# A change to a kernel

A Trainium2 kernel in raw Bass. Each change is traced through the code before it is run; then its result is given, and at the end why.

## The inputs

From the reference program:

~~~python
kernel_name = 'mk_xattn_ffn_d1_seqx_r8_38d9ca'
~~~

The reference program's inputs, by name, type and shape:

~~~text
x: float32 [8, 256, 256]
ctx_2048: float32 [8, 1601, 256]
L0_xattn_W_fc: float32 [256, 256]
L0_xattn_b_fc: float32 [256]
L0_xattn_W_q: float32 [256, 256]
L0_xattn_b_q: float32 [256]
L0_xattn_W_k: float32 [256, 256]
L0_xattn_b_k: float32 [256]
L0_xattn_W_v: float32 [256, 256, 1, 1]
L0_xattn_b_v: float32 [256]
L0_ffn_gate_w: float32 [256, 8]
L0_ffn_base_gate_up: float32 [256, 1024]
L0_ffn_base_down: float32 [512, 256]
L0_ffn_expert_gate_up: float32 [8, 256, 1024]
L0_ffn_expert_down: float32 [8, 512, 256]
~~~

## The kernel

This version passes the check below. Parts that the changes do not touch are left out, as marked.

~~~python
from contextlib import ExitStack
import concourse.bass as bass
from concourse import mybir
F32 = mybir.dt.float32
F32R = mybir.dt.float32r
I32 = mybir.dt.int32
U32 = mybir.dt.uint32
ALU = mybir.AluOpType
ACT = mybir.ActivationFunctionType
AX = mybir.AxisListType
P = 128
B = 8
NQ = 256
NK = 1601
D = 256
KC = D // P
H = 16
DH = D // H
PAIRS = H // 2
EPS = 1e-5
QT = NQ // P
KT = -(-NK // P)
GROUPS = 4
GP = PAIRS // GROUPS
GQ = 2 * GP * QT
PHASES = B * GROUPS
VS = DH + 1
GV = 2 * GP * VS
VW = GV + 32 - VS
CHUNKS = [(0, 384, 0), (384, 384, 0), (768, 384, 0), (1151, 450, 1)]
CW = max(w for _, w, _ in CHUNKS)
CP = -(-CW // 8) * 8
CT = 4
VALUE_STORES = 2 * len(CHUNKS) + 1
# ... lines 35 to 40 stand in the diff
    last = KT if c == len(CHUNKS) - 1 else 3 * c + 3
# ... lines 42 to 57 stand in the diff
LENT_FROM = PHASES - GROUPS - 1
ROWS_AT = [(LENT_FROM, 10), (LENT_FROM + 1, 4), (LENT_FROM + 1, 10), (LENT_FROM + 2, 4), (LENT_FROM + 2, 10),
           (LENT_FROM + 3, 4), (LENT_FROM + 3, 10)]
EXTRA = {at: ("rows", b) for b, at in enumerate(ROWS_AT)}
ORDER = [x for step in STEP for x in step]
AHEAD = ORDER[ORDER.index("tm"):].count("S")
def phase_items():
    items, n = [], AHEAD
    for step in STEP:
        row = []
        for text in step:
# ... lines 69 to 71 left out
            if kind == "S":
# ... lines 73 to 79 left out
NO_BANK = ("chi", "fhi", "xchi", "V", "prev", "accout", "stat", "norm")
def active(b, g, kind):
    p = GROUPS * b + g
    if kind in ("f", "chi", "fhi"):
# ... lines 84 to 86 left out
    if kind in ("S1", "tm"):
# ... lines 88 to 92 left out
    if kind in ("stat", "norm"):
        return b > 0
    if kind in ("out", "prev", "accout"):
        return p > 0
    return True
def items_of(b, g, s):
    items = [(kind, arg) for at, kind, arg in ITEMS[s] if at in (None, g) and active(b, g, kind)]
    if (GROUPS * b + g, s) in EXTRA:
        at = [kind in ("V", "prev") for kind, _ in items].index(True)
        items.insert(at, EXTRA[GROUPS * b + g, s])
    return items
PRE = [("chi", 0, 0), ("f", 0, 0), ("f", 0, 1), ("xturn", 0, 0), ("xturn", 0, 1), ("xchi", 0, 0), ("chi", 1, 0),
       ("fhi", 0, 0), ("xfc", 0, 0), ("f", 1, 0), ("f", 1, 1), ("chi", 2, 0), ("xp", 0, 0),
       ("p", 0, 0), ("p", 0, 1), ("v", 0, 0), ("v", 0, 1), ("fhi", 1, 0), ("xres", 0, 0),
       ("f", 2, 0), ("f", 2, 1), ("chi", 3, 0), ("p", 1, 0), ("p", 1, 1), ("v", 1, 0), ("v", 1, 1), ("fhi", 2, 0),
       ("f", 3, 0), ("f", 3, 1), ("chi", 4, 0), ("p", 2, 0), ("p", 2, 1), ("v", 2, 0), ("v", 2, 1), ("fhi", 3, 0)]
PRE += [("f", 4, 0), ("S", 0, 0), ("f", 4, 1), ("chi", 5, 0), ("S", 0, 1), ("p", 3, 0), ("S", 0, 2), ("p", 3, 1),
        ("S", 0, 3), ("v", 3, 0), ("S", 0, 4), ("v", 3, 1), ("fhi", 4, 0), ("S", 0, 5), ("S", 0, 6), ("S", 0, 7)]
PRE += [("f", 5, 0), ("S", 0, 8), ("f", 5, 1), ("S", 0, 9), ("p", 4, 0), ("S", 0, 10), ("p", 4, 1), ("S", 0, 11),
        ("v", 4, 0), ("S", 0, 12), ("v", 4, 1), ("fhi", 5, 0), ("S", 0, 13), ("S", 0, 14), ("S", 0, 15)]
# ... lines 113 to 117 left out
        self.n, self.later, self.bank = n, later, n % BANKS
# ... lines 119 to 152 left out
def attention(nc, t, k, x, ctx_t, x1, rows_at, gate_w, gate_up, down, w_at, slot_x, sums):
    parts_at = nc.dram_tensor("parts_at", [B, 2, D, NK], F32).ap()
    q_at = nc.dram_tensor("q_at", [B, 2, D, NQ], F32).ap()
    v_at = nc.dram_tensor("v_at", [B, P, KT, H * VS], F32).ap()
    with ExitStack() as ctx:
        def sb(name, shape, dt):
            return ctx.enter_context(nc.sbuf_tensor(name, shape, dt))
        def sem(name):
            return ctx.enter_context(nc.semaphore(name))
        raw, chi, clo, fc, fhi, flo, parts = t.raw, t.chi, t.clo, t.fc, t.fhi, t.flo, t.parts
# ... lines 163 to 167 left out
        prob = t.prob
# ... lines 169 to 173 left out
        mrow = sb("mrow", [GQ, P], F32R)
        st = [ctx.enter_context(nc.psum_tensor(f"st{i}", [P, 4 * NQ], F32)) for i in range(2)]
        acc = ctx.enter_context(nc.psum_tensor("acc", [P, 512], F32))
        side = [ctx.enter_context(nc.psum_tensor(f"side{i}", [P, 512], F32)) for i in range(BANKS)]
        side_full = sem("side_full")
# ... lines 179 to 187 left out
        first_in = [sem(f"first_in{c}") for c in range(len(CHUNKS))]
        kst_in = [sem(f"kst_in{g}") for g in range(GROUPS)]
        qst_in = [sem(f"qst_in{g}") for g in range(GROUPS)]
        v_in = [sem(f"v_in{g}") for g in range(GROUPS)]
        row_in = sem("row_in")
# ... lines 193 to 224 left out
        w_hi_done = sem("w_hi_done")
        w_lo_done = sem("w_lo_done")
        first_stats = sem("first_stats")
# ... lines 228 to 234 stand in the diff
        rest_stats = sem("rest_stats")
        rest_var = sem("rest_var")
        rest_rstd = sem("rest_rstd")
        def known(value):
            return not (isinstance(value, int) and value <= 0)
        def after(eng, s, value):
            if known(value):
                eng.wait_ge(s, value)
        def unit_full(eng, u):
            eng.wait_ge(side_full, u.full())
        def unit_out(eng, u):
            eng.wait_ge(side_free[u.bank], u.out())
        def bank_free(eng, u):
            after(eng, side_free[u.bank], u.free())
        def pe_turn_x(pe, u, b, k):
            pe.wait_ge(xn_done, QT * b + QT)
            bank_free(pe, u)
            for q in range(QT):
                mm = pe.transpose(side[u.bank][:, q * P:(q + 1) * P], xn[:, q, k * P:(k + 1) * P], t.ident[:, :])
            mm.then_inc(side_full, 1)
        def pe_fc_x(pe, u, b):
            pe.wait_ge(xlo_done, b + 1)
            bank_free(pe, u)
            for m in range(KC):
                i = 0
                for k in range(KC):
                    for wt, mov in ((t.whi, xhi), (t.whi, xlo), (t.wlo, xhi)):
                        mm = pe.matmul(side[u.bank][:, m * NQ:(m + 1) * NQ], wt[:, 0, k, m * P:(m + 1) * P],
                                       mov[:, k, :], start=(i == 0), stop=(i == 3 * KC - 1))
                        i += 1
            mm.then_inc(side_full, 1)
        def pe_proj_x(pe, u, u_fc):
            unit_out(pe, u_fc)
            bank_free(pe, u)
            for m in range(KC):
                for k in range(KC):
                    mm = pe.matmul(side[u.bank][:, m * NQ:(m + 1) * NQ], t.wq[:, k, m * P:(m + 1) * P], xfc[:, k, :],
                                   start=(k == 0), stop=(k == KC - 1))
            mm.then_inc(side_full, 1)
        def pe_resid_x(pe, u):
            bank_free(pe, u)
            for q in range(QT):
                for k in range(KC):
                    mm = pe.transpose(side[u.bank][:, q * D + k * P:q * D + (k + 1) * P],
                                      xfc[:, k, q * P:(q + 1) * P], t.ident[:, :])
            mm.then_inc(side_full, 1)
        def pe_half(pe, u, c, m, wi, hi, lo):
# ... lines 282 to 284 left out
            for k in range(KC):
                for wt, mov in ((t.whi, hi), (t.whi, lo), (t.wlo, hi)):
                    mm = pe.matmul(side[u.bank][:, 0:w], wt[:, wi, k, m * P:(m + 1) * P], mov[:, k, 0:w],
                                   start=(i == 0), stop=(i == 3 * KC - 1))
                    i += 1
            mm.then_inc(side_full, 1)
        def pe_fc(pe, u, q, c, m):
            pe.wait_ge(lo_c, q + 1)
            pe_half(pe, u, c, m, 0, chi, clo)
        def pe_proj(pe, u, q, c, m):
            pe.wait_ge(lo_f, q + 1)
            pe_half(pe, u, c, m, 1, fhi, flo)
        def pe_val(pe, u, q, c, i):
            pe.wait_ge(lo_f, q + 1)
            bank_free(pe, u)
            for j, (_, o, rows) in enumerate(chunk_tiles(c)[2 * i:2 * i + 2]):
                n = 0
                for k in range(KC):
                    for a, wt in ((fhi, t.whi), (fhi, t.wlo), (flo, t.whi)):
                        mm = pe.matmul(side[u.bank][0:rows, j * D:(j + 1) * D], a[:, k, o:o + rows], wt[:, 2, k, :],
                                       start=(n == 0), stop=(n == 3 * KC - 1))
# ... lines 306 to 320 stand in the diff
            pe.transpose(side[u.bank][0:GQ, 0:P], mxr[:, :], t.ident[:, :]).then_inc(side_full, 1)
        def pe_out(pe, u, p):
            pe.wait_ge(acc_out, p + 1)
            bank_free(pe, u)
            for q in range(QT):
                mm = pe.transpose(side[u.bank][:, q * P:(q + 1) * P], accsb[:, q * P:(q + 1) * P], t.ident[:, :])
# ... lines 327 to 339 stand in the diff
            pe.wait_ge(exp_done, KT * p + kt + 1)
            if kt == 0:
                pe.wait_ge(v_in[g], 32 * (b + 1))
                after(pe, acc_out, p)
            for j in range(4):
                mm = pe.matmul(acc[32 * j:32 * j + 32, 0:NQ], t.v[0:rows, g, kt, VS * j:VS * j + 32],
                               prob[0:rows, kt, j * NQ:(j + 1) * NQ], start=(kt == 0), stop=(kt == KT - 1))
            mm.then_inc(pv_done, 1)
        def pe_turn_rows(pe, u, b):
            pe.wait_ge(again_in, 16 * (b + 1))
            bank_free(pe, u)
            for q in range(QT):
                for c in range(KC):
                    mm = pe.transpose(side[u.bank][:, c * NQ + q * P:c * NQ + (q + 1) * P],
                                      k.again[:, q, c * P:(c + 1) * P], t.ident[:, :])
            mm.then_inc(side_full, 1)
        def pe_turn_last(pe, u):
            pe.wait_ge(rows_done, QT * B)
            bank_free(pe, u)
            for q in range(QT):
                for c in range(KC):
                    mm = pe.transpose(side[u.bank][:, c * NQ + q * P:c * NQ + (q + 1) * P],
                                      xn[:, q, c * P:(c + 1) * P], t.ident[:, :])
            mm.then_inc(side_full, 1)
        def pe_gate(pe, u, b, u_turn=None):
# ... lines 365 to 370 left out
            gate_products(pe, k, side[u.bank], b).then_inc(side_full, 1)
        def act_turned_rows(act, u, b):
            unit_full(act, u)
            after(act, rows_lo, b)
            turned = side[u.bank][:, :].rearrange("p (c n) -> p c n", c=KC)
            act.activation(k.xh[:, :, b * NQ:(b + 1) * NQ], turned, ACT.Copy)
            act.activation(k.xt[:, :, :], turned, ACT.Copy).then_inc(side_free[u.bank], 1)
        def act_turned_last(act, u):
            unit_full(act, u)
            act.activation(k.xh[:, :, N - NQ:N], side[u.bank][:, :].rearrange("p (c n) -> p c n", c=KC), ACT.Copy)\
# ... lines 381 to 384 left out
        def act_gate(act, u, b):
            unit_full(act, u)
            act.activation(k.lt[:, b * NQ:(b + 1) * NQ], side[u.bank][0:E, 0:NQ], ACT.Copy)\
               .then_inc(side_free[u.bank], 1)
        def act_exp(act, p, g, s):
            rows = key_rows(s)
            act.wait_ge(st_full, KT * p + s + 1)
            after(act, pv_done, KT * (p - 1) + s + 1)
            act.activation(prob[0:rows, s, :], st[(KT * g + s) % 2][0:rows, :], ACT.Exp,
                           scale=float(DH) ** -0.5).then_inc(exp_done, 1)
        def act_turned_x(act, u, b, k):
            unit_full(act, u)
            after(act, xlo_done, b)
            act.activation(xr[:, k, :], side[u.bank][:, 0:NQ], ACT.Copy).then_inc(side_free[u.bank], 1)
# ... lines 399 to 402 left out
        def act_fc_x(act, u):
            unit_full(act, u)
            for m in range(KC):
                op = act.activation(xfc[:, m, :], side[u.bank][:, m * NQ:(m + 1) * NQ], ACT.Relu,
                                    bias=t.bias[:, 0, m:m + 1])
            op.then_inc(side_free[u.bank], 1)
        def act_proj_x(act, u, b):
            unit_full(act, u)
            after(act, q_out, 16 * b)
            for m in range(KC):
                op = act.activation(xparts[:, 0, m, :], side[u.bank][:, m * NQ:(m + 1) * NQ], ACT.Identity,
                                    bias=t.bias[:, 1, m:m + 1])
            op.then_inc(xphi_done, 1)
        def act_chunk_high(act, q, c):
            w = CHUNKS[c][1]
            act.wait_ge(raw_in, 16 * (q + 1))
            act.activation(chi[:, :, 0:w], raw[:, :, 0:w], ACT.Copy).then_inc(hi_c, 1)
        def act_fc(act, u, q, c, m):
            w = CHUNKS[c][1]
            unit_full(act, u)
            after(act, lo_f, q)
            act.activation(fc[:, m, 0:w], side[u.bank][:, 0:w], ACT.Relu, bias=t.bias[:, 0, m:m + 1])\
               .then_inc(side_free[u.bank], 1)
        def act_fc_high(act, u_fc, c):
# ... lines 427 to 429 left out
            act.activation(fhi[:, :, 0:w], fc[:, :, 0:w], ACT.Copy).then_inc(hi_f, 1)
        def act_proj(act, u, q, c, m):
            w = CHUNKS[c][1]
            unit_full(act, u)
            after(act, parts_out, 32 * q)
            act.activation(parts[:, 0, m, 0:w], side[u.bank][:, 0:w], ACT.Identity, bias=t.bias[:, 2, m:m + 1])\
               .then_inc(phi_done, 1)
        def act_val(act, u, b, c, i):
            tiles = chunk_tiles(c)[2 * i:2 * i + 2]
            unit_full(act, u)
            after(act, v_out, 16 * (VALUE_STORES * b + 2 * c))
            same = len(tiles) == 2 and tiles[1][2] == P
            for j, k in [(0, 2)] if same else [(j, 1) for j in range(len(tiles))]:
                rows = tiles[j][2]
                dst = vst[0:rows, 2 * i + j:2 * i + j + k, :].rearrange("p k (h s) -> p k h s", s=VS)
                op = act.activation(dst[:, :, :, 0:DH], side[u.bank][0:rows, j * D:(j + k) * D]
                                    .rearrange("p (k h s) -> p k h s", k=k, s=DH), ACT.Copy)
# ... lines 447 to 453 stand in the diff
            dve.wait_ge(x1_ready, GROUPS * (b + 1))
            for q in range(QT):
                dve.bn_stats(t.stats[:, q, :], res[:, q, :]).then_inc(ln_done, 1)
# ... lines 457 to 470 left out
        def dve_low_last(dve, u):
            dve.wait_ge(last_hi, 1)
            dve.tensor_tensor(k.xl[:, :, N - NQ:N], side[u.bank][:, :].rearrange("p (c n) -> p c n", c=KC),
                              k.xh[:, :, N - NQ:N].bitcast(F32), ALU.subtract).then_inc(side_free[u.bank], 1)
        def dve_normalise_x(dve, b):
            dve.wait_ge(xin_in, 16 * (b + 1))
            after(dve, rows_out, 16 * (b - 2))
# ... lines 478 to 480 left out
        def dve_proj_x(dve, u, b):
            dve.wait_ge(xphi_done, b + 1)
            for m in range(KC):
                op = dve.scalar_tensor_tensor(xparts[:, 1, m, :], in0=side[u.bank][:, m * NQ:(m + 1) * NQ],
# ... lines 485 to 487 left out
        def dve_resid_x(dve, u, b):
            unit_full(dve, u)
            after(dve, res_in, b)
            dve.tensor_tensor(resx[:, :, :], side[u.bank][:, :].rearrange("p (q d) -> p q d", q=QT), xin[:, :, :],
                              ALU.add).then_inc(side_free[u.bank], 1)
        def dve_proj(dve, u, q, c, m):
            w = CHUNKS[c][1]
            dve.wait_ge(phi_done, KC * q + m + 1)
            dve.scalar_tensor_tensor(parts[:, 1, m, 0:w], in0=side[u.bank][:, 0:w], scalar=t.bias[:, 2, m:m + 1],
                                     in1=parts[:, 0, m, 0:w].bitcast(F32), op0=ALU.add, op1=ALU.subtract)\
               .then_inc(side_free[u.bank], 1)
        def dve_score(dve, u, p, n):
            r, hq = divmod(n, GQ)
            if n == 0:
                after(dve, mx_done, p - 1)
            unit_full(dve, u)
            dve.tensor_reduce(mx[:, p % 2, hq, r:r + 1], side[u.bank][:, 0:RANGES[r][1]], AX.X, ALU.max)\
# ... lines 505 to 509 left out
        def dve_acc_out(dve, p):
            dve.wait_ge(pv_done, KT * (p + 1))
            after(dve, x1_ready, p)
            dve.tensor_copy(accsb[:, :], acc[:, 0:NQ]).then_inc(acc_out, 1)
        def dve_out(dve, u, p, b, g):
            unit_full(dve, u)
            o = side[u.bank][:, 0:NQ].rearrange("p (q j s) -> p q j s", q=QT, s=32)
            dve.reciprocal(rec[:, :, :], o[:, :, :, DH]).then_inc(rec_done, 1)
# ... lines 518 to 574 left out
        def sp_load_piece(sp, p):
            e, i = weight_piece(p)
            after(sp, piece_out, 32 * p)
# ... lines 578 to 590 left out
        def sp_lent_free(sp):
            b, g = divmod(LENT_FROM - 1, GROUPS)
            unit_full(sp, body_unit(b, b, g, "S1", SCORES - 1))
            sp.wait_ge(exp_done, KT * (LENT_FROM - 1) + 8)
# ... lines 595 to 608 left out
        def sp_store_keys(sp, u, b, c, m):
            o, w, lead = CHUNKS[c]
            unit_out(sp, u)
            sp.dma_start(parts_at[b][:, m * P:(m + 1) * P, o + lead:o + w].rearrange("q p n -> p q n"),
                         parts[:, :, m, lead:w].bitcast(F32)).then_inc(parts_out, 16)
        def sp_store_queries(sp, u, b):
            unit_out(sp, u)
            sp.dma_start(q_at[b].rearrange("q (k p) n -> p (q k) n", p=P),
                         xparts[:, :, :, :].rearrange("p q k n -> p (q k) n").bitcast(F32)).then_inc(q_out, 16)
        def sp_store_values(sp, u_val, b, c):
# ... lines 619 to 622 left out
            for i, (kt, _, rows) in enumerate(tiles[2:]):
                sp.dma_start(v_at[b][0:rows, kt, :], vst[0:rows, 2 + i, :]).then_inc(v_out, 16)
        def rows_of(at, b, part):
            return at[b][part].rearrange("(a r) n -> r a n", r=32)
        def sp_load_queries(sp, b, g):
            if g == 0:
                sp.wait_ge(q_out, 16 * (b + 1))
# ... lines 630 to 643 stand in the diff
            sp_load_keys(sp, b, g, 0, NK, kst_in[g])
            sp_load_queries(sp, b, g)
        def sp_load_values(sp, b, g):
            if g == 0:
                sp.wait_ge(v_out, 16 * VALUE_STORES * (b + 1))
            cols = slice(GV * g, GV * (g + 1))
            rows = key_rows(KT - 1)
            sp.dma_start(t.v[0:rows, g, KT - 1, 0:GV], v_at[b][0:rows, KT - 1, cols]).then_inc(v_in[g], 16)
# ... lines 652 to 659 stand in the diff
        def behind(b, g, n):
            return (b + (g + n) // GROUPS, (g + n) % GROUPS)
        def before(b, g):
            return (b, g - 1) if g else (b - 1, GROUPS - 1)
# ... lines 664 to 666 left out
        def resid_unit(b, at):
            if at == 0:
                return before_unit(("xres", 0, 0))
            return body_unit(b - 1, at - 1, 1, "xres", 0) if isinstance(b, int) else                 Unit(BODY_AT[1, 1, "xres", 0] - UNITS, b - 1)
        def last_scores(units):
            return list({u.bank: u for u in units}.values())
        def pre_scores(p):
            return last_scores([before_unit(u) for u in PRE if u[0] == "S" and u[1] == p])
        def body_scores(b, at, g):
            return last_scores([body_unit(b, at, g, "S1", n) for n in range(AHEAD, SCORES)])
        def rows_of_phase(p):
            return [(s, EXTRA[p, s][1]) for s in range(KT) if EXTRA.get((p, s), ("", 0))[0] == "rows"]
        def rows_unit(b):
            p = [p for (p, s), item in EXTRA.items() if item == ("rows", b)][0]
            at, g = divmod(p, GROUPS)
            return body_unit(at, at, g, "rows", b)
        with nc.Block() as block:
            @block.sync
            def _(sp):
                tokens = x.rearrange("b (t p) d -> p (b t) d", p=P)
                w = CHUNKS[0][1]
                sp.dma_start(raw[:, :, 0:w], ctx_t[0].rearrange("(k p) n -> p k n", p=P)[:, :, 0:w]).then_inc(raw_in, 16)
                for i in range(3):
                    sp.dma_start(t.wraw[:, i, :, :], t.weights[i].rearrange("(c p) n -> p c n", p=P))\
                      .then_inc(w_in[i], 16)
# ... lines 692 to 703 stand in the diff
                    for m in range(KC):
                        sp_store_keys(sp, before_unit(("p", q, m)), b, c, m)
                    sp_store_values(sp, [before_unit(("v", q, i)) for i in range(2)], b, c)
                    if q + 3 < FIRST_CHUNKS + 2:
                        sp_load_chunk(sp, q + 3, *divmod(q + 3, len(CHUNKS)))
                    if b == 0:
                        o, w, lead = CHUNKS[c]
                        sp.wait_ge(parts_out, 32 * (q + 1))
                        for g in range(2):
                            sp_load_keys(sp, 0, g, o + lead, o + w, first_in[c])
# ... lines 714 to 717 left out
                sp_load_x(sp, 1, before_unit(("xres", 0, 0)))
                sp_max_row(sp, before_unit(("tm", 0, 0)), 0)
                def body(b, at):
                    for g in range(GROUPS):
# ... lines 722 to 732 left out
                        if g == 2 and at + 2 < B:
                            sp_load_x(sp, b + 2, body_unit(b, at, 1, "xres", 0))
# ... lines 735 to 751 left out
                        if g == 1 and at + 1 < B:
                            sp_store_queries(sp, body_unit(b, at, g, "xp", 0), b + 1)
                        if last + 1 < PHASES:
                            sp_max_row(sp, body_unit(b, at, g, "tm", 0), behind(b, g, 1)[1])
# ... lines 756 to 825 left out
            def _(act):
# ... lines 827 to 831 left out
                for kind, q, arg in PRE:
# ... lines 833 to 841 left out
                    elif kind == "chi":
# ... lines 843 to 850 left out
                    elif kind == "fhi":
# ... lines 852 to 856 left out
                    elif kind == "tm":
                        act_max_row(act, before_unit((kind, q, arg)), 0)
                act.wait_ge(rest_var, 1)
                def body(b, at):
                    for g in range(GROUPS):
                        p = GROUPS * b + g
                        for s in range(KT):
                            act_exp(act, p, g, s)
                            for kind, arg in items_of(at, g, s):
                                if kind == "xchi":
                                    act_high_x(act, [body_unit(b, at, g, "xturn", k) for k in range(KC)])
                                elif kind == "chi":
                                    act_chunk_high(act, p + 6, behind(b, g, 6)[1])
                                elif kind == "fhi":
                                    act_fc_high(act, [body_unit(b, at, g, "f", m) for m in range(KC)],
                                                behind(b, g, 6)[1])
                                elif kind == "xturn":
# ... lines 874 to 876 left out
                                elif kind == "xp":
# ... lines 878 to 884 left out
                                elif kind == "tm":
                                    act_max_row(act, body_unit(b, at, g, kind, arg), p + 1)
                                elif kind == "rows":
# ... lines 888 to 892 left out
                    act_gate(act, Unit(AT_END + 1 + b), b)
                act_turned_last(act, Unit(AT_END + B))
                act_gate(act, Unit(AT_END + B + 1), B - 1)
# ... lines 896 to 902 stand in the diff
                        done[0] += 1
                        op.then_inc(s, 1)
                        if wait:
# ... lines 906 to 919 left out
                for kind, q, arg in PRE:
                    if kind == "xp":
                        dve_proj_x(dve, before_unit((kind, q, arg)), 0)
                    elif kind == "xres":
# ... lines 924 to 926 left out
                    elif kind == "S":
# ... lines 928 to 931 left out
                def body(b, at):
                    for g in range(GROUPS):
# ... lines 934 to 936 left out
                        for s in range(KT):
                            for kind, arg in items_of(at, g, s):
                                if kind == "xp":
                                    dve_proj_x(dve, body_unit(b, at, g, kind, arg), b + 1)
                                elif kind == "xres":
# ... lines 942 to 948 left out
                                elif kind == "accout":
# ... lines 950 to 954 left out
                                elif kind == "norm":
                                    dve_normalise_rows(dve, b - 1, body_unit(b, at, 0, "xturn", 1) if at + 1 < B
# ... lines 957 to 964 left out
            def _(pe):
                for kind, q, arg in PRE:
                    c = q % len(CHUNKS)
                    if kind == "xturn":
# ... lines 969 to 972 left out
                    elif kind == "xp":
                        pe_proj_x(pe, before_unit((kind, q, arg)), before_unit(("xfc", 0, 0)))
                    elif kind == "xres":
# ... lines 976 to 984 left out
                    elif kind == "v":
                        pe_val(pe, before_unit((kind, q, arg)), q, c, arg)
                    elif kind == "S":
# ... lines 988 to 1000 stand in the diff
                        p = GROUPS * b + g
                        for s in range(KT):
                            pe_transposed_scores(pe, p, g, s)
                            for kind, arg in items_of(at, g, s):
                                if kind == "V":
                                    pe_values(pe, p, b, g, arg)
                                elif kind == "prev":
                                    pe_values(pe, p - 1, *before(b, g), arg)
                                elif kind == "xturn":
# ... lines 1010 to 1012 left out
                                elif kind == "xp":
                                    pe_proj_x(pe, body_unit(b, at, g, kind, arg), body_unit(b, at, 0, "xfc", 0))
                                elif kind == "xres":
# ... lines 1016 to 1027 left out
                                elif kind == "tm":
# ... lines 1029 to 1031 left out
                                elif kind == "rows":
                                    pe_turn_rows(pe, body_unit(b, at, g, kind, arg), arg)
                batches(pe, body)
                for kt in range(8, KT):
                    pe_values(pe, PHASES - 1, B - 1, GROUPS - 1, kt)
# ... lines 1037 to 1041 left out
I = 512
E = 8
TOP = 2
FT = I // P
N = B * NQ
T = N // P
TW = 512
# ... lines 1049 to 1062 left out
SLOT_TILES = (TOP * N + E * (P - 1)) // P
XG = 4
YG = 5
ROW = D + 2
# ... lines 1067 to 1073 left out
def gate_products(pe, k, bank, b):
    i = 0
    for c in range(KC):
        for w, a in ((k.gwh, k.xh), (k.gwl, k.xh), (k.gwh, k.xl)):
            mm = pe.matmul(bank[0:E, 0:NQ], w[:, c, :], a[:, c, b * NQ:(b + 1) * NQ], start=(i == 0),
# ... lines 1079 to 1084 left out
def ffn(nc, ident, both, x1, rows_at, w_at, slot_x, acc, out):
    with ExitStack() as ctx:
        def sb(name, shape, dt=F32):
            return ctx.enter_context(nc.sbuf_tensor(name, shape, dt))
        def sem(name):
            return ctx.enter_context(nc.semaphore(name))
        def bank(name):
            return ctx.enter_context(nc.psum_tensor(name, [P, 512], F32))
        xh, xl, wb, lt = both.xh, both.xl, both.wb, both.lt
        with ExitStack() as lent:
            def lend(name, shape, dt=F32):
                return lent.enter_context(nc.sbuf_tensor(name, shape, dt))
            lend("shared", [P, LENT])
            y = lend("y", [P, T, D])
            rows = lend("rows", [P, T, ROW])
# ... lines 1100 to 1111 left out
        below, ones = [ranking[:, 2 + i, 0:P] for i in range(2)]
# ... lines 1113 to 1127 left out
        tiles = [sb(f"tiles{i}", [P, E]) for i in range(2)]
# ... lines 1129 to 1137 left out
        rows_of = sb("rows_of", [P, SLOT_TILES], U32)
        pg = [bank(f"pg{i}") for i in range(2)]
        pu = [bank(f"pu{i}") for i in range(2)]
        py = [bank(f"py{i}") for i in range(4)]
# ... lines 1142 to 1182 left out
        def after(eng, s, value):
            if value > 0:
                eng.wait_ge(s, value)
# ... lines 1186 to 1213 left out
        with nc.Block() as block:
            @block.sync
            def _(sp):
# ... lines 1217 to 1219 left out
                sp.dma_start(rows[:, :, 0:D], rows_at[:, :, :]).then_inc(rows_in, 16)
# ... lines 1221 to 1250 left out
            def _(pool):
# ... lines 1252 to 1269 left out
                pool.tensor_copy(rows[:, :, D + 1:D + 2].bitcast(U32), goal[:, :].unsqueeze(2)).then_inc(rows_ready, 1)
                pool.wait_ge(routed, 1)
                for k in range(TOP):
                    for half in range(2):
# ... lines 1274 to 1277 left out
                        for i in some:
                            pool.indirect_dma_start(
                                out=slot_x, out_offset=bass.IndirectOffsetOnAxis(ap=slots[:, i, k:k + 1], axis=0),
                                in_=rows[:, i, :], in_offset=None).then_inc(rows_out[half], 16)
# ... lines 1282 to 1292 left out
            def _(dve):
# ... lines 1294 to 1381 left out
                def product(n):
                    dve.wait_ge(sg_done, n + 1)
                    dve.wait_ge(up_full, n + 1)
                    after(dve, hg_turned, n)
                    dve.tensor_tensor(hg[:, :], sg[:, :], pu[0][:, :], ALU.mult).then_inc(hg_done, 1)
                def scaled(n):
                    dve.wait_ge(yg_full, n + 1)
                    dve.tensor_copy(rows_of[:, n:n + 1], xg[:, n % XG, D + 1:D + 2].bitcast(U32)).then_inc(yg_row, 1)
                    after(dve, yg_out, 16 * (n - YG + 1))
# ... lines 1391 to 1403 left out
            def _(act):
                def shared_high(c, f):
                    n = FT * c + f
                    act.wait_ge(mul_done, n + 1)
                    after(act, y_full, TQ * c)
# ... lines 1409 to 1416 left out
                def turn_x(n):
                    act.wait_ge(xg_turned, n + 1)
                    after(act, up_full, n - 1)
                    act.activation(xgh[n % 2][:, :, :], py[2][:, 0:D].rearrange("p (k q) -> p k q", k=KC), ACT.Copy)\
                       .then_inc(xgh_done, 1)
                for c in range(TC):
                    for f in range(FT):
                        n = FT * c + f
                        act.wait_ge(g_full, n + 1)
                        after(act, mul_done, n - 1)
                        act.activation(sil[f % 2][:, :], pg[f % 2][:, :], ACT.Silu).then_inc(sil_done, 1)
                        if n < POOL_N:
                            act.activation(up_copy[f % 2][:, :], pu[f % 2][:, :], ACT.Copy).then_inc(up_copied, 1)
                        if f == 1 and 0 < c <= POOL_TC:
                            copy_y(c - 1)
# ... lines 1432 to 1440 stand in the diff
                    act.activation(hgh[:, :, :], pu[1][:, :].rearrange("p (f q) -> p f q", f=FT), ACT.Copy)\
                       .then_inc(hgh_done, 1)
                for n in range(SLOT_TILES):
                    act.wait_ge(gate_full, n + 1)
                    after(act, hg_done, n)
# ... lines 1446 to 1448 left out
                    if n + 1 < SLOT_TILES:
                        turn_x(n + 1)
# ... lines 1451 to 1459 left out
            def _(pe):
                def counts():
# ... lines 1462 to 1465 left out
                    pe.matmul(py[3][:, T * E:2 * T * E].rearrange("p (e t) -> p e t", t=T), ones,
                              sel[:, :, :].rearrange("p t e -> p e t"), start=True, stop=True)\
                      .then_inc(count_full, 1)
                def gate_up(c, f, load=None):
                    n, loaded = FT * c + f, None
                    after(pe, mul_done, n - 1)
                    for dst, o in ((pg[f % 2], f * P), (pu[f % 2], I + f * P)):
                        i = 0
                        for a, part in ((xh, 0), (xh, WE), (xl, 0)):
                            for ck in range(KC):
                                at = part + ck * 2 * I + o
                                mm = pe.matmul(dst[:, :], wb[:, at:at + P], a[:, ck, c * TW:(c + 1) * TW],
# ... lines 1478 to 1483 left out
                    mm.then_inc(g_full, 1)
                    return loaded
                def down(c):
                    pe.wait_ge(hl_done, FT * (c + 1))
                    for q in range(TQ):
# ... lines 1489 to 1491 left out
                        after(pe, y_copied if n - 4 < TQ * POOL_TC else y_done, n - 3)
                        i = 0
                        for a, part in ((hh, 0), (hh, WE), (hl, 0)):
                            for f in range(FT):
                                at = part + WD + f * D
                                mm = pe.matmul(py[q][:, 0:D], a[:, f, q * P:(q + 1) * P], wb[:, at:at + D],
                                               start=(i == 0), stop=(i == 3 * FT - 1))
                                i += 1
                        mm.then_inc(y_full, 1)
                def last_results(q, blocks):
                    i = 0
                    for f in blocks:
                        for a, part in ((hh, 0), (hh, WE), (hl, 0)):
                            at = part + WD + f * D
                            mm = pe.matmul(last_y[q][:, 0:D], a[:, f, q * P:(q + 1) * P], wb[:, at:at + D],
# ... lines 1507 to 1520 left out
                def turn_x(n):
                    pe.wait_ge(xg_in[n % XG], 16 * (n // XG + 1))
                    after(pe, xgl_done, n)
                    for ck in range(KC):
                        mm = pe.transpose(py[2][:, ck * P:(ck + 1) * P], xg[:, n % XG, ck * P:(ck + 1) * P], ident[:, :])
                    mm.then_inc(xg_turned, 1)
                def turn_h(n):
                    pe.wait_ge(hg_done, n + 1)
                    after(pe, hgl_done, n)
                    for f in range(FT):
                        mm = pe.transpose(pu[1][:, f * P:(f + 1) * P], hg[:, f * P:(f + 1) * P], ident[:, :])
                    mm.then_inc(hg_turned, 1)
# ... lines 1533 to 1536 left out
                def up_half(n, w, dst, o, full, load):
                    i, loaded = 0, None
                    for a, part in ((xgh, 0), (xgh, WE), (xgl, 0)):
                        for ck in range(KC):
                            mm = pe.matmul(dst[:, :], a[n % 2][:, ck, :],
# ... lines 1542 to 1546 left out
                    mm.then_inc(full, 1)
                    return loaded
                def down_half(n, w):
                    pe.wait_ge(hgl_done, n + 1)
                    after(pe, yg_done, n)
                    i = 0
                    for a, part in ((hgh, 0), (hgh, WE), (hgl, 0)):
                        for f in range(FT):
                            mm = pe.matmul(py[1][:, 0:D], a[:, f, :],
                                           wall[:, bass.ds(w * W2 + part + WD + f * D, D)],
                                           start=(i == 0), stop=(i == 3 * FT - 1))
                            i += 1
                    mm.then_inc(yg_full, 1)
                for i in range(T):
                    mm = pe.transpose(py[2][:, i * E:(i + 1) * E], lt[:, i * P:(i + 1) * P], ident[0:E, 0:E])
                mm.then_inc(lt_turned, 1)
# ... lines 1563 to 1574 left out
                for n in range(SLOT_TILES):
                    pe.wait_ge(xgl_done, n + 1)
                    after(pe, sg_done, n - 1)
# ... lines 1578 to 1586 left out
                    if n + 1 < SLOT_TILES:
                        turn_x(n + 1)
# ... lines 1589 to 1596 left out
    pass
def attend(nc, t, k, x, ctx_t, w_fc, b_fc, w_q, b_q, w_k, b_k, w_v, b_v, x1, rows_at, gate_w, gate_up, down, w_at,
           slot_x, acc):
    with ExitStack() as ctx:
# ... lines 1601 to 1607 stand in the diff
        t.bias_in = [b_fc, b_q, b_k]
        t.bv = sb("bv", [P, D], F32)
        t.ident = k.ident
        t.stats = sb("stats", [P, B * QT, 6], F32)
# ... lines 1612 to 1614 left out
        lent = t.prob[:, :, :].rearrange("p k n -> p (k n)")
# ... lines 1616 to 1618 left out
        t.ones = lent[0:PAIRS, o + 3 * KC * D:o + 3 * KC * D + NK]
# ... lines 1620 to 1624 left out
def program(nc, x, ctx_t, w_fc, b_fc, w_q, b_q, w_k, b_k, w_v, b_v, gate_w, gate_up, down, out):
    x1 = nc.dram_tensor("x1", [B, NQ, D], F32).ap()
# ... lines 1627 to 1631 left out
    with ExitStack() as ctx:
        def sb(name, shape, dt=F32):
            return ctx.enter_context(nc.sbuf_tensor(name, shape, dt))
# ... lines 1635 to 1640 left out
        with ExitStack() as place:
            def first(name, shape, dt=F32):
                return place.enter_context(nc.sbuf_tensor(name, shape, dt))
            t.raw = first("raw", [P, KC, CP])
            t.chi = first("chi", [P, KC, CP], F32R)
            t.clo = first("clo", [P, KC, CP], F32R)
            t.fc = first("fc", [P, KC, CP])
            t.fhi = first("fhi", [P, KC, CP], F32R)
# ... lines 1649 to 1652 left out
            t.xr = first("xr", [P, KC, NQ])
            t.xhi = first("xhi", [P, KC, NQ], F32R)
            t.xlo = first("xlo", [P, KC, NQ], F32R)
            t.xfc = first("xfc", [P, KC, NQ])
            t.xparts = first("xparts", [P, 2, KC, NQ], F32R)
# ... lines 1658 to 1663 left out
        with ExitStack() as place:
            def then(name, shape, dt=F32):
                return place.enter_context(nc.sbuf_tensor(name, shape, dt))
# ... lines 1667 to 1700 left out
~~~

## The check

Each version is built for the chip and then run in the instruction-level simulator with its race detector on. The run must end, and the outputs must be finite and agree with the reference within bounds. A version can fail by a data race, a semaphore race, a deadlock, NaN or inf, wrong values, a read of memory that it has not written, or a refusal by the build. The simulator fills memory that was never written with NaN and refuses most reads of bytes that still belong to an earlier tile.

## Change 1, to the kernel above

~~~diff
--- before.py
+++ after.py
@@ -35,6 +35,8 @@
 RANGES = [(0, 402), (402, 400), (802, 400), (NK - 400, 400)]
 SCORES = len(RANGES) * GQ
 BANKS = 3
+HALF = P // 2
+PART_ROWS = 3 * DH
 def key_rows(kt):
     return min(P, NK - kt * P)
 def chunk_tiles(c):
@@ -42,16 +44,16 @@
     return [(kt, kt * P - CHUNKS[c][0], key_rows(kt)) for kt in range(3 * c, last)]
 STEP = [
     ["p 0", "0 xturn 0", "p 1", "1 stat"],
-    ["S", "v 0", "S", "0 xturn 1"],
-    ["S"],
-    ["S", "S", "v 1", "S", "chi", "S"],
-    ["S", "S", "1 norm", "prev 8", "prev 9", "prev 10", "prev 11", "prev 12", "accout", "S", "0 xchi"],
+    ["S", "S", "v 0", "0 xturn 1"],
+    ["S", "S"],
+    ["S", "S", "v 1", "chi", "S", "S"],
+    ["S", "S", "1 norm", "prev 8", "prev 9", "prev 10", "prev 11", "prev 12", "accout", "0 xchi"],
     ["S", "S", "f 0", "S", "S"],
-    ["S", "f 1", "S", "S"],
-    ["fhi", "S", "out", "V 0", "V 1", "S"],
+    ["S", "S", "f 1", "S"],
+    ["fhi", "S", "S", "out", "V 0", "V 1"],
     ["S", "S", "0 xfc"],
     ["S", "S"],
-    ["1 xp", "S", "1 xres", "V 2", "V 3", "V 4", "V 5", "tm", "S"],
+    ["S", "1 xp", "1 xres", "V 2", "V 3", "V 4", "V 5", "tm", "S"],
     ["S", "S"],
     ["S", "S", "V 6", "V 7", "S", "S", "S"],
 ]
@@ -228,7 +230,6 @@
         first_var = sem("first_var")
         first_rstd = sem("first_rstd")
         set_done = sem("set_done")
-        zero_done = sem("zero_done")
         ones_done = sem("ones_done")
         ones_in = sem("ones_in")
         empty_done = sem("empty_done")
@@ -306,15 +307,15 @@
                         n += 1
             mm.then_inc(side_full, 1)
         def pe_stack_in(pe, b, g):
-            pe.wait_ge(kst_in[g], 48 * (b if g < 2 else b + 1))
+            pe.wait_ge(kst_in[g], 96 * (b if g < 2 else b + 1))
             pe.wait_ge(qst_in[g], 96 * (b + 1))
         def pe_score(pe, u, g, n):
             bank_free(pe, u)
             r, hq = divmod(n, GQ)
             o, w = RANGES[r]
-            pair, col = GP * g + hq // 4, hq % 4
-            pe.matmul(side[u.bank][:, 0:w], t.qst[0:96, pair, col * P:(col + 1) * P], t.kst[0:96, pair, o:o + w],
-                      start=True, stop=True).then_inc(side_full, 1)
+            pair, q, at = GP * g + hq // 4, hq // 2 % QT, HALF * (hq % 2)
+            pe.matmul(side[u.bank][:, 0:w], t.qst[at:at + PART_ROWS, pair, q * P:(q + 1) * P],
+                      t.kst[at:at + PART_ROWS, pair, o:o + w], start=True, stop=True).then_inc(side_full, 1)
         def pe_turn_max(pe, u, p):
             pe.wait_ge(mx_done, p + 1)
             bank_free(pe, u)
@@ -327,13 +328,14 @@
             mm.then_inc(side_full, 1)
         def pe_transposed_scores(pe, p, g, s):
             if s == 0:
-                pe.wait_ge(row_in, 16 * (p + 1))
+                pe.wait_ge(row_in, 32 * (p + 1))
             after(pe, exp_done, KT * p + s - 1)
             rows, into = key_rows(s), st[(KT * g + s) % 2]
-            for i in range(GP):
-                mm = pe.matmul(into[0:rows, i * 2 * NQ:(i + 1) * 2 * NQ],
-                               t.kst[0:97, GP * g + i, s * P:s * P + rows],
-                               t.qst[0:97, GP * g + i, :], start=True, stop=True)
+            for i, j in ((0, 0), (1, 1), (1, 0), (0, 1)):
+                at, end = HALF * j, HALF * j + PART_ROWS + 1
+                mm = pe.matmul(into[0:rows, (2 * i + j) * NQ:(2 * i + j + 1) * NQ],
+                               t.kst[at:end, GP * g + i, s * P:s * P + rows],
+                               t.qst[at:end, GP * g + i, :], start=True, stop=True)
             mm.then_inc(st_full, 1)
         def pe_values(pe, p, b, g, kt):
             rows = key_rows(kt)
@@ -447,7 +449,7 @@
             op.then_inc(side_free[u.bank], 1)
         def act_max_row(act, u, p):
             unit_full(act, u)
-            after(act, row_in, 16 * p)
+            after(act, row_in, 32 * p)
             act.activation(mrow[:, :], side[u.bank][0:GQ, 0:P], ACT.Copy, scale=-1.0)\
                .then_inc(side_free[u.bank], 1)
         def dve_statistics(dve, b):
@@ -630,14 +632,16 @@
             pairs = slice(GP * g, GP * g + GP)
             for i, part in enumerate((0, 0, 1)):
                 for j in range(2):
-                    r = 16 * j
-                    sp.dma_start(t.qst[32 * i + r:32 * i + r + 16, pairs, j * NQ:(j + 1) * NQ].bitcast(F32),
-                                 rows_of(q_at, b, part)[r:r + 16, pairs, :]).then_inc(qst_in[g], 16)
+                    at = HALF * j + DH * i
+                    sp.dma_start(t.qst[at:at + DH, pairs, :].bitcast(F32),
+                                 rows_of(q_at, b, part)[DH * j:DH * (j + 1), pairs, :]).then_inc(qst_in[g], 16)
         def sp_load_keys(sp, b, g, o, end, s):
             pairs = slice(GP * g, GP * g + GP)
             for i, part in ((1, 1), (0, 0), (2, 0)):
-                sp.dma_start(t.kst[32 * i:32 * i + 32, pairs, o:end].bitcast(F32),
-                             rows_of(parts_at, b, part)[:, pairs, o:end]).then_inc(s, 16)
+                for j in range(2):
+                    at = HALF * j + DH * i
+                    sp.dma_start(t.kst[at:at + DH, pairs, o:end].bitcast(F32),
+                                 rows_of(parts_at, b, part)[DH * j:DH * (j + 1), pairs, o:end]).then_inc(s, 16)
         def sp_load_group(sp, b, g):
             if g == 0:
                 sp.wait_ge(parts_out, 32 * len(CHUNKS) * (b + 1))
@@ -652,8 +656,10 @@
             sp.dma_start(t.v[:, g, 0:KT - 1, 0:GV], v_at[b][:, 0:KT - 1, cols]).then_inc(v_in[g], 16)
         def sp_max_row(sp, u, g):
             unit_out(sp, u)
-            sp.dma_start(t.qst[96:97, GP * g:GP * (g + 1), :].rearrange("p a n -> p (a n)").bitcast(F32),
-                         mrow[:, :].bitcast(F32)).then_inc(row_in, 16)
+            for j in range(2):
+                at = HALF * j + PART_ROWS
+                sp.dma_start(t.qst[at:at + 1, GP * g:GP * (g + 1), :].rearrange("p a n -> p (a n)").bitcast(F32),
+                             mrow[j:GQ:2, :].bitcast(F32)).then_inc(row_in, 16)
         def sp_store(sp, b):
             sp.wait_ge(x1_ready, GROUPS * (b + 1))
             sp.dma_start(x1[b].rearrange("(t p) d -> p t d", p=P), res[:, :, :]).then_inc(x1_out, 16)
@@ -692,12 +698,14 @@
                     if i == 0:
                         sp.dma_start(xin[:, :, :], tokens[:, 0:QT, :]).then_inc(xin_in, 16)
                 sp.wait_ge(ones_done, 1)
-                sp.dma_start(t.kst[96:97, :, :].rearrange("p a n -> p (a n)").bitcast(F32), t.ones).then_inc(ones_in, 16)
+                for j in range(2):
+                    at = HALF * j + PART_ROWS
+                    sp.dma_start(t.kst[at:at + 1, :, :].rearrange("p a n -> p (a n)").bitcast(F32), t.ones)\
+                      .then_inc(ones_in, 16)
                 sp_load_chunk(sp, 1, 0, 1)
                 sp.dma_start(t.xrest[:, :, :], tokens[:, QT:, :]).then_inc(t.x_rest_in, 16)
                 sp_load_chunk(sp, 2, 0, 2)
                 sp_store_queries(sp, before_unit(("xp", 0, 0)), 0)
-                sp.wait_ge(zero_done, 1)
                 sp.wait_ge(set_done, 5)
                 for q in range(FIRST_CHUNKS):
                     b, c = divmod(q, len(CHUNKS))
@@ -896,7 +904,6 @@
             @block.vector
             def _(dve):
                 dve.memset(t.ones, 1.0).then_inc(ones_done, 1)
-                dve.memset(t.qst[0:96, :, :].bitcast(F32), 0.0).then_inc(zero_done, 1)
                 def count(s):
                     done = [0]
                     def step(op, wait):
@@ -988,13 +995,13 @@
                         if arg == 0:
                             pe.wait_ge(qst_in[q], 96)
                         if q == 0 and arg == 0:
-                            pe.wait_ge(first_in[0], 96)
+                            pe.wait_ge(first_in[0], 192)
                         if q == 0 and arg % GQ == 0 and arg // GQ + 1 < len(CHUNKS):
-                            pe.wait_ge(first_in[arg // GQ + 1], 96)
+                            pe.wait_ge(first_in[arg // GQ + 1], 192)
                         pe_score(pe, before_unit((kind, q, arg)), q, arg)
                     elif kind == "tm":
                         pe_turn_max(pe, before_unit((kind, q, arg)), 0)
-                pe.wait_ge(ones_in, 16)
+                pe.wait_ge(ones_in, 32)
                 pe.wait_ge(set_done, 5)
                 def body(b, at):
                     for g in range(GROUPS):
@@ -1432,9 +1439,9 @@
                         if f > 0:
                             shared_high(c, f - 1)
                     shared_high(c, FT - 1)
+                turn_x(0)
                 for e, a in FIRST_LATE:
                     load_part(act, place(e), w_at, e, a, late_in)
-                turn_x(0)
                 def turn_h(n):
                     act.wait_ge(hg_turned, n + 1)
                     after(act, yg_full, n)
@@ -1601,7 +1608,7 @@
         def sb(name, shape, dt):
             return ctx.enter_context(nc.sbuf_tensor(name, shape, dt))
         t.kst = sb("kst", [P, PAIRS, NK], F32R)
-        t.qst = sb("qst", [P, PAIRS, 2 * NQ], F32R)
+        t.qst = sb("qst", [P, PAIRS, NQ], F32R)
         t.v = sb("v", [P, GROUPS, KT, VW], F32)
         t.prob = sb("prob", [P, KT, 4 * NQ], F32)
         t.bias = sb("bias", [P, 3, KC], F32)
~~~

### Trace

1. The hunks in order.
- New constants are `HALF`=64 and `PART_ROWS`=48.
- `STEP` reorders S, v, f, chi and xp.
- `zero_done` and the `qst` memset go.
- `pe_stack_in` waits for 96 units per `kst` load.
- `pe_score` reads 48 rows at partition 0 or 64.
- `pe_transposed_scores` issues four matmuls of 49 rows, in the order (0,0),(1,1),(1,0),(0,1), and waits 32 per phase on `row_in`.
- `act_max_row` waits `32 * p`.
- Query and key loads move to partitions 64j+16i, and keys now take six DMAs.
- `sp_max_row` and the ones row each take two DMAs.
- `first_in` waits become 192 and `ones_in` 32.
- In `ffn`, ACT's `turn_x(0)` moves before the `FIRST_LATE` loads.
- `qst` shrinks from 16 KiB to 8 KiB per partition.

2. Head rows. `rows_of` gives D = 32a + r, and head j of pair a has r in 16j..16j+15. For j=1, i=2, at = 64+32 = 96, so rows 96..111 take r 16..31. Queries use parts (0,0,1) for i=0,1,2. Keys use part 0 at i=0, 1 at i=1 and 0 at i=2. The products are qhi·khi, qhi·klo and qlo·khi, all within head j. The old zero blocks masked the other head, which is now on separate partitions. Nothing reads 49..63 or 113..127: scores read 0..47 or 64..111, and transposed scores read 0..48 or 64..112. The removed memset therefore leaves no unwritten byte in those reads.

3. Score index. SCORES = 4·8 = 32.
- n=0: pair 2g, q 0, at 0.
- n=1: same pair and q, at 64.
- n=2: q 1, at 0.
- n=7: pair 2g+1, q 1, at 64.
- n=31: r=3, hq=7, columns 1201..1600.

So hq = 4·pair + 2·q + j. `mrow[j:GQ:2]` takes rows j, j+2, j+4, j+6, which are pair 0 q 0, pair 0 q 1, pair 1 q 0, pair 1 q 1. That is 4·128 = 512 values against a destination of 2·256 = 512. For j=1 the slice 1:8:2 still has four rows. The partition step of 2 is a DMA's, in dim 0, not a compute operand's. The max lands in the right place.

4. Counts.
- A key load is 3·2·16 = 96. `kst_in[0]` has its first load counted under `first_in`, so 96b is right; groups 2 and 3 need 96(b+1).
- `first_in[c]` gets two groups, 192.
- `qst_in` stays 3·2·16 = 96.
- `ones_in` gets 32, and PE waits for it before any transposed score. PE reads the 49th row only after that.

5. `row_in`. Can the two DMAs of phase p+1 fill a wait for phase p? `sp_max_row` first does `unit_out`, which needs `act_max_row` of its phase. That one waits `row_in` at 32p, so all earlier row DMAs have landed. PE's 32(p+1) can only be met by both of phase p. The same wait protects `mrow` from overwrite. For p=0 the wait is skipped and nothing is in flight. For p=31 the needed value is 1024, from 32 phases of 32. This closes.

6. `STEP` counts. Old S per step is 0,2,1,4,3,4,3,2,2,2,2,2,5 = 32. New is 0,2,2,4,2,4,3,2,2,2,2,2,5 = 32. After "tm" there are 1+2+5 = 8 in both, so `AHEAD` stays 8 and the prologue's set for phase 1 still fits. EXTRA rows are inserted before the first V or prev of steps 4 and 10, both still present.

7. Can the reorder lock the ring of three banks? Units are numbered from the same lists that PE, ACT and DVE walk. In step 4 DVE reaches `accout` after its two scores, and PE issues prev 8..12 after those same scores, so PE needs nothing beyond `accout` first. In step 3 `chi` comes before two scores; its `raw_in` wait is for a chunk loaded ahead, and its readers f 0 and f 1 are in steps 5 and 6. In step 10 `xp` needs xfc of step 8, released by ACT. In step 7 `out` needs `acc_out` of step 4. No printed cycle appears. The SP lines between these stores are left out.

8. New operand legality. Both sides of each matmul start at 0 or 64, allowed starts in the Trainium skill's TensorE page, and they agree. Widths of 400, 402 and 256 fit a bank. K of 48 or 49 stays within 64 rows.

9. Row tiles in one bank. `st` is [128,1024] fp32, two banks. (0,0) writes columns 0..255 in bank 0 from rows 0..63. (1,1) writes 768..1023 in bank 1 from rows 64..127. (1,0) writes 512..767 in bank 1 from rows 0..63. (0,1) writes 256..511 in bank 0 from rows 64..127. Can the second and third overlap? They are adjacent, use different row tiles and share bank 1. The Trainium skill on PSUM says two TensorE writes from different row tiles of one tiling mode into one bank × quadrant raise a collision, and no semaphore stands between these. The first runs beside the second with a start offset of about 4 ns, so the third could begin just as the second ends. The exposure is a few nanoseconds on hardware. Whether the simulator's detector treats same-queue matmuls as unordered is not shown. This stays open as a risk, not a certainty.

10. Do scores have the same trouble? Successive units take successive `side` banks, and a bank's reuse waits for its consumer's release. The pair at 0 and 64 therefore writes different banks, or its second waits for that release. For `st_full`, only (0,1) increments; the TensorE page says matmuls complete in program order, so ACT's read of both banks is covered. Each is a single group with `start=True, stop=True`, so a later flag clear harms no open sum.

11. Reuse of `st`. PE waits `exp_done` at KT·p+s−1, which is the exponent two tiles earlier on the same buffer. With s=0, p=1 it is 12, that is tiles 0..11 of phase 0; index 13 uses the buffer of index 11. This is kept.

12. `zero_done` guarded the memset against the first query loads; with the memset gone nothing else needs it. `set_done` still stands.

13. ACT `turn_x(0)` waits for `xg_turned` 1, from PE's `turn_x(0)`, which waits `xg_in[0]` and therefore the scatter. Would that need the late loads? The late loads bring expert weights, and a turn of x uses `ident` alone. Issuing the loads later only strengthens their reuse ordering. The PE lines before it are left out; printed ones show no `late_in` wait.

14. Weighing. Layout, counts and numbering agree. The riskiest new access is the third transposed-score matmul into bank 1 after one from the other row tile. In-order start and completion on TensorE orders the bytes, while a strict bank check across row tiles would object. The forecast is a pass, with a race report as the main alternative.

Verdict before the run: it passes the check (chance of passing: 66 in 100).

### Result

The version failed with a data race.

~~~text
PsumBankConflict: PSUM bank conflict (core 0): PE WRITE(st0) and the earlier PE WRITE(st0) both use PSUM bank 1, partitions 0-31, and nothing orders them: the earlier instruction is PE instruction #295 and engine PE is only synchronized with PE instructions through #292. PSUM collision: two Tensor Engine matmuls from different row tiles (stationary operands at SBUF partitions 64 and 0, tiling mode 64x128) write the same PSUM bank quadrant (partitions 0-127 and 0-127) without ordering. The PE array runs different row tiles of one tiling mode concurrently; on trn2 this is NRT error 1004 (PSUM_COLLISION) at 4 or more fp32 columns per matmul and silently wrong sums at 1-2 columns.
Prior Instruction I-7105 :  PE Matmult out=[dt.float32@st0_set+768:[[1024, 128], [1, 256]]] in=[dt.float32r@qst_set+131328:[[2048, 49], [1, 256]], dt.float32r@kst_set+821313:[[12808, 49], [1, 128]]] start_tensor_calc=True stop_tensor_calc=True tile_size=(64, 128) tile_position=(64, 0) 
Current Instruction I-7106 :  PE Matmult out=[dt.float32@st0_set+512:[[1024, 128], [1, 256]]] in=[dt.float32r@qst_set+256:[[2048, 49], [1, 256]], dt.float32r@kst_set+1601:[[12808, 49], [1, 128]]] start_tensor_calc=True stop_tensor_calc=True tile_size=(64, 128) tile_position=(0, 0) 
~~~

## Trying a fix

Step 9 found this. I-7105 is pair (1,1), position (64, 0), `st0` offset 768; I-7106 is (1,0), position (0, 0), offset 512: both bank 1, unordered. (0,0) and (0,1) share bank 0 likewise. The bank must follow `j`, and `pe_values` must read accordingly.

~~~diff
--- before.py
+++ after.py
@@ -334,5 +334,5 @@
             for i, j in ((0, 0), (1, 1), (1, 0), (0, 1)):
                 at, end = HALF * j, HALF * j + PART_ROWS + 1
-                mm = pe.matmul(into[0:rows, (2 * i + j) * NQ:(2 * i + j + 1) * NQ],
+                mm = pe.matmul(into[0:rows, (2 * j + i) * NQ:(2 * j + i + 1) * NQ],
                                t.kst[at:end, GP * g + i, s * P:s * P + rows],
                                t.qst[at:end, GP * g + i, :], start=True, stop=True)
@@ -346,5 +346,6 @@
             for j in range(4):
                 mm = pe.matmul(acc[32 * j:32 * j + 32, 0:NQ], t.v[0:rows, g, kt, VS * j:VS * j + 32],
-                               prob[0:rows, kt, j * NQ:(j + 1) * NQ], start=(kt == 0), stop=(kt == KT - 1))
+                               prob[0:rows, kt, (2 * (j % 2) + j // 2) * NQ:(2 * (j % 2) + j // 2 + 1) * NQ],
+                               start=(kt == 0), stop=(kt == KT - 1))
             mm.then_inc(pv_done, 1)
         def pe_turn_rows(pe, u, b):
~~~

Row tile 0 now writes only columns 0..511, bank 0, and row tile 64 only 512..1023, bank 1. Exponents copy that order, and `pe_values` takes heads 0, 1, 2, 3 from blocks 0, 2, 1, 3, which undoes the permutation. No count or space changes. The run stopped at PE instruction #295, so a later fault in the reordered steps, the smaller `qst` or the left-out SP lines may still be hidden; a pass is likelier. Chance of passing: 83 in 100.

The patched version passed the check.

The run confirms that the patched version passes this check; it was not run on a chip. The patch cures the fault: each row tile keeps its own bank of `st`, and `pe_values` follows the new block order. It adds no wait and gives up nothing of the change, the alternation of row tiles included. The forecast's "The run stopped at PE instruction #295" is false: #295 is the earlier matmul, I-7105; the report came at I-7106.

## Why change 1 failed

The Trainium skill's PSUM page decides the case: TensorE writes from different row tiles of one tiling mode into one bank and quadrant need ordering, even on disjoint columns, and issue order does not give it. Before the change `t.kst[0:97, ...]` exceeded 64 rows, so these matmuls all used one full-height row tile.

A chip is exposed too: the page reports error 1004 from 4 fp32 columns up, and these have 256.

The trace in hindsight. Step 9 found the pair and the rule, then called it "a risk, not a certainty" because "Whether the simulator's detector treats same-queue matmuls as unordered is not shown". The detector's behaviour was indeed not shown, but the PSUM page had already settled what the code owes: it leaves synchronisation between row tiles to software, and the four-entry loop prints no wait. Step 9's "The exposure is a few nanoseconds on hardware" is unsupported: the 4 ns of the TensorE page is the offset between two starts, not a bound on how long the writes overlap, and that page has different row tiles running concurrently.

Step 14 then leaned on "In-order start and completion on TensorE orders the bytes". Byte order is not the hazard; the shared bank is.

Step 9 also never compared the new row tiles with the operands that they replaced, which would have shown a hazard that the change itself brought in. The head order that the repair relies on was right in steps 2 and 3.

To carry over. When a change makes matmuls start at different SBUF partitions, as by splitting one tall contraction, list row tile and PSUM bank for each in issue order. Any two from different row tiles of one tiling mode in one bank and quadrant, with no wait or explicit drain that orders the later after the earlier, are a fault, however disjoint their columns.
